# A change to a kernel

A Trainium2 kernel in Tile for eight cores. Each change is traced through the code before it is run; then its result is given, and at the end why.

## The inputs

From the reference program:

~~~python
kernel_name = 'mk_prb_d2_jaxref_r8_fef1eb'
~~~

The reference program's inputs, by name, type and shape, before any split over the cores:

~~~text
L0_attn_x: bfloat16 [4, 1024, 128]
L0_attn_log_A_real: bfloat16 [128, 64]
L0_attn_A_imag: bfloat16 [128, 64]
L0_attn_C_re: bfloat16 [128, 64]
L0_attn_C_im: bfloat16 [128, 64]
L0_attn_log_dt: bfloat16 [128]
L0_attn_D: bfloat16 [128]
L0_attn_ln_w: bfloat16 [128]
L0_attn_ln_b: bfloat16 [128]
L0_ffn_Wg: bfloat16 [8, 128]
L0_ffn_W1: bfloat16 [8, 341, 128]
L0_ffn_W2: bfloat16 [8, 341, 128]
L0_ffn_W3: bfloat16 [8, 128, 341]
L1_attn_W_query: bfloat16 [128, 128]
L1_attn_W_key: bfloat16 [128, 128]
L1_attn_W_value: bfloat16 [128, 128]
L1_ffn_Wg: bfloat16 [128, 8]
L1_ffn_bg: bfloat16 [8]
L1_ffn_Wt: bfloat16 [128, 1]
L1_ffn_bt: bfloat16 [1]
L1_ffn_W1: bfloat16 [8, 128, 512]
L1_ffn_b1: bfloat16 [8, 512]
L1_ffn_W2: bfloat16 [8, 512, 128]
L1_ffn_b2: bfloat16 [8, 128]
~~~

## The kernel

This version passes the check below. Parts that the changes do not touch are left out, as marked.

~~~python
import math
import concourse.bass as bass
from concourse import mybir
from concourse.masks import make_identity
BF = mybir.dt.bfloat16
F32 = mybir.dt.float32
ACTF = mybir.ActivationFunctionType
ALU = mybir.AluOpType
AX = mybir.AxisListType
ET = mybir.EngineType
GROUPS = [list(range(8))]
CORES = ("core_a", "core_b", "hbm")
MAGIC = 12582912.0
TWO_PI = 2.0 * math.pi
# ... lines 15 to 17 left out
GELU_SET = "gelu_apprx_tanh_and_others"
EXP_SET = "exp_and_others"
LNEXP_SET = "natural_log_exp_and_others"
def input_shard_spec():
    return {
# ... lines 23 to 27 left out
        "L0_attn_log_dt": (CORES,),
        "L0_ffn_W1": (CORES, None, None),
        "L0_ffn_W2": (CORES, None, None),
        "L0_ffn_W3": (CORES, None, None),
    }
def bc(ap, axis, n):
    ap = ap.unsqueeze(axis)
    shape = list(ap.shape)
    shape[axis] = n
    return ap.broadcast_to(shape)
def kernel(tc, ins, outs):
    nc = tc.nc
    ins = {k: v[tuple(slice(None) for _ in v.shape)] for k, v in ins.items()}
    with (
        tc.sbuf_pool(name="sb", bufs=1) as sb,
        tc.sbuf_pool(name="wk", bufs=3) as wk,
# ... lines 44 to 49 left out
    ):
        body(tc, nc, ins, outs, sb, wk, dr, ps1, ps2, pacc, pmisc)
def body(tc, nc, ins, outs, sb, wk, dr, ps1, ps2, pacc, pmisc):
    V, S, G, T = nc.vector, nc.scalar, nc.gpsimd, nc.tensor
    def view(t, shape):
        n = 1
        for s in shape[1:]:
            n *= s
        ap = t[0 : shape[0], 0:n]
        if len(shape) == 3:
            ap = ap.rearrange("p (a b) -> p a b", a=shape[1])
        elif len(shape) == 4:
            ap = ap.rearrange("p (a b c) -> p a b c", a=shape[1], b=shape[2])
        return ap
    def bank(pool, tag, shape, dtype=F32):
        t = pool.tile([128, 512 if dtype == F32 else 1024], dtype, name=tag, tag=tag)
        return view(t, shape)
    def misc(shape, dtype=F32):
        return bank(pmisc, "misc", shape, dtype)
    def h1b(shape=(128, 512), dtype=F32):
        return bank(ps1, "h1", shape, dtype)
    def h2b(shape=(128, 512), dtype=F32):
        return bank(ps2, "h2", shape, dtype)
    def accb(shape=(128, 512), dtype=F32):
        return bank(pacc, "acc", shape, dtype)
    SPD, ACD = nc.sync.dma_start, nc.scalar.dma_start
    x = sb.tile([128, 4, 128], BF, name="x")
    prmA_n = sb.tile([24, 128], BF, name="prmA_n")
    prmB_n = sb.tile([16, 128], BF, name="prmB_n")
    ldt = sb.tile([8, 2], BF, name="ldt")
    w12a = sb.tile([128, 2, 2, 128], BF, name="w12a")
    w12c = sb.tile([128, 2, 128], BF, name="w12c")
    w3n = sb.tile([128, 384], BF, name="w3n")
    wg0 = sb.tile([8, 128], BF, name="wg0")
# ... lines 84 to 100 stand in the diff
    lnw = sb.tile([128, 128], BF, name="lnw")
    lnb = sb.tile([128, 128], BF, name="lnb")
    for t, nme in ((dB, "L0_attn_D"), (lnw, "L0_attn_ln_w"), (lnb, "L0_attn_ln_b")):
        SPD(out=t[:], in_=ins[nme].partition_broadcast(128))
    wqkv = sb.tile([128, 3, 128], BF, name="wqkv")
    for i, nme in enumerate(["L1_attn_W_query", "L1_attn_W_key", "L1_attn_W_value"]):
        SPD(out=wqkv[:, i], in_=ins[nme][:, :])
    b1n = sb.tile([32, 128], BF, name="b1n")
    SPD(out=b1n[:], in_=ins["L1_ffn_b1"].rearrange("e (c f) -> (e c) f", f=128))
    b2n = sb.tile([8, 128], BF, name="b2n")
    SPD(out=b2n[:], in_=ins["L1_ffn_b2"][:, :])
    wgt = sb.tile([128, 9], BF, name="wgt")
    SPD(out=wgt[:, 0:8], in_=ins["L1_ffn_Wg"][:, :])
    SPD(out=wgt[:, 8:9], in_=ins["L1_ffn_Wt"][:, :])
# ... lines 115 to 131 stand in the diff
    G.memset(flip[:], 0.0)
    G.affine_select(
        out=flip[:], in_=flip[:], compare_op=ALU.not_equal, fill=1.0, base=-127, pattern=[[1, 128]], channel_multiplier=1
# ... lines 135 to 149 stand in the diff
    xc = sb.tile([128, 8, 64], BF, name="xc")
    ys = sb.tile([128, 8, 64], BF, name="ys")
    yc = sb.tile([128, 8, 64], BF, name="yc")
    xsend = sb.tile([128, 512], BF, name="xsend")
    xall = sb.tile([128, 8, 512], BF, name="xall")
    xo = [sb.tile([128, 128], BF, name=f"xo{t}") for t in range(4)]
    og = [sb.tile([128, 8, 128], BF, name=f"og{t}") for t in range(4)]
    AG = "R p f -> S p R f"
    A2A = "R p S f -> S p R f"
    shared = [w[:] for w in wall] + [xc[:], yc[:], xall[:]] + [o[:] for o in og]
    with tc.collective(replica_groups=GROUPS, shared_outs=shared, sems=10) as cc:
        def gather(slot, dst, src):
            n = cc.remote_dma_broadcast_einops(dst, src, remote_sem=cc.sems[slot], repeat=AG)
            cc.wait_inc(cc.sems[slot], n, acquire=[dst])
        def a2a(slot, dst, src):
            n = cc.remote_dma_broadcast_einops(dst, src, remote_sem=cc.sems[slot], rearrange=A2A)
            cc.wait_inc(cc.sems[slot], n, acquire=[dst])
        st0 = sb.tile([128, 4, 6], F32, name="st0")
        mv = sb.tile([128, 4, 2], F32, name="mv")
        for t in range(4):
            V.bn_stats(st0[:, t], x[:, t])
        for t in range(4):
            V.bn_aggr(mv[:, t], st0[:, t])
        lgv = sb.tile([128, 4], F32, name="lgv")
        rstd = sb.tile([128, 4], F32, name="rstd")
        S.activation(lgv[:], mv[:, :, 1], ACTF.Ln, bias=eps[:])
        S.activation(rstd[:], lgv[:], ACTF.Exp, scale=-0.5)
# ... lines 177 to 182 stand in the diff
            for i in range(2):
                if c < 2:
                    T.transpose(pw[:, i * n : i * n + k], w12a[:, i, c], ident[:])
                else:
                    T.transpose(pw[:, i * n : i * n + n], w12c[0:n, i], ident[0:n, 0:n])
            T.transpose(pw[:, 2 * n : 2 * n + 128], w3n[:, c * 128 : (c + 1) * 128], ident[:])
            return pw[:, 0 : 2 * n + 128]
        pw0 = wchunk(0)
        S.copy(wch[0][:], pw0)
# ... lines 192 to 230 stand in the diff
            cnt[0] += 1
            return sm[:, cnt[0] - 1]
        def vtt(a, b, op):
            o = small()
            V.tensor_tensor(o, a, b, op)
            return o
        def gtt(a, b, op):
            o = small()
            G.tensor_tensor(o, a, b, op)
            return o
        def gts(a, s1, op0, s2=None, op1=None):
            o = small()
            if s2 is None:
                G.tensor_scalar(o, a, s1, None, op0)
            else:
                G.tensor_scalar(o, a, s1, s2, op0, op1)
            return o
        alpha = vtt(av, dtv, ALU.mult)
        wt = small()
# ... lines 250 to 255 stand in the diff
        V.tensor_tensor(lg[:], bc(sE[:], 1, 4), bc(mv[:, :, 0], 2, 8), ALU.mult)
        V.tensor_tensor(lg[:], pl[:, 0:4], lg[:], ALU.subtract)
        m8 = sb.tile([128, 4, 8], F32, name="m8")
        for t in range(4):
            V.max(m8[:, t], lg[:, t])
        msum = sb.tile([128, 4], F32, name="msum")
# ... lines 262 to 286 stand in the diff
        ab2 = sb.tile([128, 2, 8], F32, name="ab2")
        sn2 = sb.tile([128, 2, 8], F32, name="sn2")
        cs2 = sb.tile([128, 2, 8], F32, name="cs2")
        ra = sb.tile([128, 8, 128], F32, name="ra")
# ... lines 291 to 369 stand in the diff
            S.activation(ra[:], rr[:], ACTF.Abs)
        def bg_sin():
            S.activation(sint[:], rr[:], ACTF.Sin, scale=TWO_PI)
        def bg_cos():
            S.activation(cost[:], ra[:], ACTF.Sin, scale=-TWO_PI, bias=halfpi[:])
        def bg_vt(ri):
            V.tensor_tensor(vt[:, :, ri], mag[:], (cost, sint)[ri][:], ALU.mult)
        def bg_et(half):
            pe = misc([128, 8, 128], BF)
            for i in range(8):
                p, ri = half * 4 + i // 2, i % 2
                T.transpose(pe[:, i], vt[:, p, ri], ident[:])
            S.copy(et[:, half * 4 : half * 4 + 4].rearrange("p a b m -> p (a b) m"), pe)
        def bg_k():
            pk = misc([16, 128])
            for p in range(8):
                for ri in range(2):
                    o = p * 32 + ri * 16
                    T.matmul(pk, wkm[:, o : o + 16], vt[:, p, ri], start=(p == 0 and ri == 0), stop=(p == 7 and ri == 1))
            V.tensor_copy(krev[:, 127:255], pk)
            SPD(out=kd[:], in_=krev[:])
            kap = kd[:]
            SPD(out=hank[:], in_=bass.AP(kap.tensor, kap.offset, [[1, 128], [256, 16], [1, 128]]))
        xcv = xc[:].rearrange("p r (t h) -> p (r t) h", h=16)
        def bg_stage1():
            pS = misc([128, 2, 8, 32])
            for p in range(8):
                for hh in range(2):
                    for ri in range(2):
                        T.matmul(
                            pS[hh * 64 : hh * 64 + 64, ri, p],
                            et[:, p, ri, hh * 64 : hh * 64 + 64],
                            xcv[:, :, 2 * p + hh],
                            start=True,
                            stop=True,
                        )
            t1 = sb.tile([128, 2, 8, 32], F32, name="t1")
            t2 = sb.tile([128, 2, 8, 32], F32, name="t2")
            spv = sp[:].rearrange("p a (b c) j -> p a b (c j)", c=4)
            for ri in range(2):
                V.tensor_tensor(t1[:, ri], pS[:, ri], bc(d["pr"], 2, 32), ALU.mult)
                V.tensor_tensor(t2[:, ri], pS[:, ri], bc(d["pi"], 2, 32), ALU.mult)
            V.tensor_tensor(spv[:, 0], t1[:, 0], t2[:, 1], ALU.subtract)
            V.scalar_tensor_tensor(
                spv[:, 1].rearrange("p a b -> p (a b)"),
                t1[:, 1].rearrange("p a b -> p (a b)"),
                -1.0,
                t2[:, 0].rearrange("p a b -> p (a b)"),
# ... lines 418 to 434 stand in the diff
                S.copy(hb[sl, hh].rearrange("p a b c -> p (a b c)"), hs[sl, 0:2].rearrange("p a c j -> p (a c j)"))
        def bg_stage3():
            pY = misc([128, 16, 32])
            for h in range(16):
                p, hh = h // 2, h % 2
                T.matmul(pY[:, h], hank[:, h], xcv[:, :, h], start=True, stop=False)
                T.matmul(pY[:, h], vt[:, p, 0], hb[:, hh, 0, p], start=False, stop=False)
                T.matmul(pY[:, h], vt[:, p, 1], hb[:, hh, 1, p], start=False, stop=True)
            S.copy(ys[:].rearrange("p s (t h) -> p (s t) h", h=16), pY.rearrange("p h c -> p c h"))
            a2a(4, yc[:], ys[:])
        xd = sb.tile([128, 4, 128], F32, name="xd")
        xb = sb.tile([128, 4, 128], F32, name="xb")
        r = sb.tile([128, 4, 128], F32, name="r")
        def bg_xd():
            G.tensor_tensor(xd[:], xn[:], bc(dB[:], 1, 4), ALU.mult)
            G.tensor_tensor(xd[:], xd[:], xn[:], ALU.add)
            G.tensor_tensor(xb[:], x[:], bc(lnb[:], 1, 4), ALU.add)
        def stats(src, name):
            st = sb.tile([128, 4, 6], F32, name=name + "_st")
            m = sb.tile([128, 4, 2], F32, name=name + "_mv")
            ve = sb.tile([128, 4], F32, name=name + "_ve")
            rs = sb.tile([128, 4], F32, name=name + "_rs")
            for t in range(4):
                V.bn_stats(st[:, t], src[:, t])
            for t in range(4):
                V.bn_aggr(m[:, t], st[:, t])
            V.tensor_scalar(ve[:], m[:, :, 1], 1e-5, None, ALU.add)
            G.tensor_tensor(rs[:], ve[:], mhalf[:], ALU.pow)
            return m, rs
        def bg_r1():
            V.tensor_tensor(
                r[:].rearrange("p t (r h) -> p t r h", r=8),
                yc[:].rearrange("p r (t h) -> p t r h", t=4),
                xd[:].rearrange("p t (r h) -> p t r h", r=8),
                ALU.add,
            )
            d["lnr"] = stats(r, "lnr")
        def bg_r2():
            m, rs = d["lnr"]
            for t in range(4):
                V.tensor_scalar(r[:, t], r[:, t], m[:, t, 0:1], rs[:, t : t + 1], ALU.subtract, ALU.mult)
            G.tensor_tensor(r[:], r[:], bc(lnw[:], 1, 4), ALU.mult)
            G.tensor_tensor(xb[:], r[:], xb[:], ALU.add)
        w1b = sb.tile([128, 8, 512], BF, name="w1b")
        w2b = sb.tile([128, 8, 4, 128], BF, name="w2b")
        def bg_loads():
            SPD(out=w1b[:], in_=ins["L1_ffn_W1"].rearrange("e d f -> d e f"))
            SPD(
                out=w2b[:].rearrange("p e c d -> p (e c) d"),
                in_=ins["L1_ffn_W2"].rearrange("e (c f) d -> f (e c) d", f=128),
            )
        b1T = sb.tile([128, 32], F32, name="b1T")
# ... lines 487 to 493 stand in the diff
            T.transpose(pq[:, 0:32], b1n[:], ident[0:32, 0:32])
            for i in range(2):
# ... lines 496 to 503 stand in the diff
            T.matmul(pm[:, 128:256], cm[:], wqkv[:, 2], start=True, stop=True)
            V.tensor_copy(mt0[:], pm[:, 0:1])
            V.tensor_scalar(mt[:], pm[:, 0:128], mt0[:], None, ALU.subtract)
# ... lines 507 to 520 stand in the diff
        pend = []
        def w3_step(e, c, hid):
            n = CH[c]
            for t in range(4):
                T.matmul(
                    po[:, t],
                    hid[0:n, t * 128 : (t + 1) * 128],
                    wall[c][0:n, e, 2 * CS[c] : 2 * CS[c] + 128],
                    start=(e == 0 and c == 0 and t == 0),
                    stop=(e == 7 and c == 2 and t == 3),
                    skip_group_check=True,
                )
        def moe0_step(s):
            c, e = s // 8, s % 8
            n = CH[c]
            p1 = h1b()
            p2 = h2b()
            T.matmul(p1[0:n], wall[c][:, e, 0:n], xnT[:], start=True, stop=True)
            T.matmul(p2[0:n], wall[c][:, e, CS[c] : CS[c] + n], xg[e][:], start=True, stop=True)
# ... lines 540 to 546 stand in the diff
            else:
                V.tensor_tensor(hid[0:n], sl_[0:n], p2[0:n], ALU.mult)
            pend.append((e, c, hid))
# ... lines 550 to 573 stand in the diff
            moe0_step(s)
            if s + 2 < 8:
                make_xg(s + 2)
            for f in BG0.get(s, ()):
# ... lines 578 to 593 stand in the diff
        G.memset(xsend[0:1, :], 1.0)
        gather(5, xall[:], xsend[:])
        gl = sb.tile([128, 4, 9], F32, name="gl")
        gm = sb.tile([128, 4], F32, name="gm")
        ge = sb.tile([128, 4, 8], F32, name="ge")
        gd = sb.tile([128, 4, 8], F32, name="gd")
        th1 = sb.tile([128, 4], F32, name="th1")
        g1s = sb.tile([128, 4], F32, name="g1s")
        w1s = sb.tile([128, 4], F32, name="w1s")
        w1z = sb.tile([128, 4], F32, name="w1z")
        wv = sb.tile([128, 4, 8], F32, name="wv")
        wvb = sb.tile([128, 4, 8], BF, name="wvb")
        wT = sb.tile([8, 512], BF, name="wT")
        acc = sb.tile([128, 4, 128], F32, name="acc1")
        def f_gate1():
            pl1 = misc([128, 4, 9])
            for t in range(4):
                T.matmul(pl1[:, t], xn1T[:, t * 128 : (t + 1) * 128], wgt[:], start=True, stop=False)
                T.matmul(pl1[:, t], ones[0:1, :], bgt[:], start=False, stop=True)
            V.tensor_copy(gl[:], pl1)
            V.tensor_reduce(gm[:], gl[:, :, 0:8], AX.X, ALU.max)
            V.tensor_tensor(ge[:], gl[:, :, 0:8], bc(gm[:], 2, 8), ALU.subtract)
        def f_gate2():
            S.activation(ge[:], ge[:], ACTF.Tanh, scale=0.5)
            S.activation(th1[:], gl[:, :, 8], ACTF.Tanh, scale=0.5)
            V.tensor_scalar(gd[:], ge[:], -1.0, 1.0, ALU.mult, ALU.add)
            V.reciprocal(gd[:], gd[:])
            V.scalar_tensor_tensor(ge[:], ge[:], 1.0, gd[:], ALU.add, ALU.mult)
            V.tensor_scalar(th1[:], th1[:], 0.0625, 0.0625, ALU.mult, ALU.add)
            V.tensor_reduce(g1s[:], ge[:], AX.X, ALU.add)
            V.reciprocal(g1s[:], g1s[:])
            V.tensor_tensor(ge[:], ge[:], bc(g1s[:], 2, 8), ALU.mult)
            V.tensor_tensor(ge[:], ge[:], bc(th1[:], 2, 8), ALU.subtract)
            V.tensor_scalar(ge[:], ge[:], 0.0, None, ALU.max)
            V.tensor_reduce(w1s[:], ge[:], AX.X, ALU.add)
            V.tensor_scalar(w1z[:], w1s[:], 0.0, None, ALU.is_equal)
            V.tensor_tensor(w1s[:], w1s[:], w1z[:], ALU.add)
            V.reciprocal(w1s[:], w1s[:])
            V.tensor_tensor(wv[:], ge[:], bc(w1s[:], 2, 8), ALU.mult)
            G.tensor_copy(wvb[:], wv[:])
        def f_b2a():
            pwT = misc([8, 512], BF)
            for t in range(4):
                T.transpose(pwT[:, t * 128 : (t + 1) * 128], wvb[:, t], ident[:])
            V.tensor_copy(wT[:], pwT)
        def f_b2b():
            pb2 = misc([128, 4, 128])
            for t in range(4):
                T.matmul(pb2[:, t], wT[:, t * 128 : (t + 1) * 128], b2n[:], start=True, stop=True)
            V.tensor_tensor(acc[:], acc[:], pb2, ALU.add)
# ... lines 644 to 649 left out
        def f_kt():
            pk_ = misc([128, 512])
            T.matmul(pk_, mt[:], xn1T[:], start=True, stop=True)
            V.tensor_copy(kT[:], pk_)
        def xsl(s, lo, hi):
            return xpair[:, bass.ds(base, 1), s, lo:hi].rearrange("p a b -> p (a b)")
        def f_v(s):
            pv = misc([128, 4, 128])
            for i in range(4):
                T.matmul(pv[:, i], xsl(s, i * 128, i * 128 + 128), wv0[:], start=True, stop=True)
            V.tensor_copy(vv[:, s * 4 : s * 4 + 4, 0:128], pv)
        def f_max(t, s):
            ps = misc([128, 512])
            T.matmul(ps, kT[:, t * 128 : (t + 1) * 128], xsl(s, 0, 512), start=True, stop=True)
            V.tensor_reduce(mx[:, t, s : s + 1], ps, AX.X, ALU.max)
        def f_m1():
            V.tensor_tensor(mxn[:], mx[:, :, 0], mx[:, :, 1], ALU.max)
            V.tensor_scalar(mxb[:], mxn[:], -1.0, None, ALU.mult)
        def f_m2():
            pmx = misc([1, 512], BF)
            for t in range(4):
                T.transpose(pmx[:, t * 128 : (t + 1) * 128], mxb[:, t : t + 1], ident[:])
            V.tensor_copy(kT[0:1, :], pmx)
        def w2_step(e, c, hh, eo):
            for t in range(4):
                T.matmul(
                    eo[:, t], hh[:, t * 128 : (t + 1) * 128], w2b[:, e, c], start=(c == 0 and t == 0), stop=(c == 3 and t == 3),
                    skip_group_check=True,
                )
            if c == 3:
                for t in range(4):
                    V.scalar_tensor_tensor(
                        acc[:, t], eo[:, t], wv[:, t, e : e + 1], (x1 if e == 0 else acc)[:, t], ALU.mult, ALU.add
                    )
        BG1 = {
# ... lines 685 to 699 stand in the diff
            if c == 0:
                eos[e] = h1b((128, 4, 128))
            ph = h2b()
            T.matmul(ph, w1b[:, e, c * 128 : (c + 1) * 128], xn1T[:], start=True, stop=True)
            hh = wk.tile([128, 512], BF, name="hh")
            S.activation(hh[:], ph, ACTF.Gelu_apprx_tanh, bias=b1T[:, s : s + 1])
            pend.append((e, c, hh, eos[e]))
            if len(pend) > 2:
                w2_step(*pend.pop(0))
            for f in BG1.get(s, ()):
                f()
        S.preload_act_table_set(EXP_SET)
        def st(t, s):
            ps = h2b([128, 4, 128])
            for i in range(4):
                T.matmul(
                    ps[:, i], xsl(s, i * 128, i * 128 + 128), kT[:, t * 128 : (t + 1) * 128], start=True, stop=True
                )
            pT = wk.tile([128, 4, 128], BF, name="pT", bufs=4)
            S.activation(pT[:], ps, ACTF.Exp, scale=1.0 / math.sqrt(128.0))
            return pT
        rden = sb.tile([128, 4], F32, name="rden")
        outv = outs[0].rearrange("b (h t p) d -> t p (b h) d", h=2, t=4)
        def finish(t, pTs):
            pv = misc([128, 129])
            for i in range(8):
                T.matmul(pv, pTs[i // 4][:, i % 4], vv[:, i, 0:129], start=(i == 0), stop=(i == 7))
            V.reciprocal(rden[:, t : t + 1], pv[:, 128:129])
            V.scalar_tensor_tensor(xo[t][:], pv[:, 0:128], rden[:, t : t + 1], acc[:, t], ALU.mult, ALU.add)
            gather(6 + t, og[t][:], xo[t][:])
            SPD(out=outv[t], in_=og[t][:])
        first = [st(0, 0), st(0, 1)]
# ... lines 732 to 739 left out
~~~

## The check

Each version is built for the chip and then run in the instruction-level simulator with its race detector on. The run must end, and the outputs must be finite and agree with the reference within bounds. A version can fail by a data race, a semaphore race, a deadlock, NaN or inf, wrong values, a read of memory that it has not written, or a refusal by the build. The simulator fills memory that was never written with NaN and refuses most reads of bytes that still belong to an earlier tile. Tile gives a tile its slot at its first write; tiles of one tag take their slots in the order in which the code first writes them, while other ready work may be reordered; a deadlock over slots is found when the kernel is built. The race detector takes semaphore waits and drains, with what follows from them, as order. Queue order serves between TensorE's matmuls and transposes, except in the row-tile case below; on another engine it does not order a compute instruction's write after an earlier compute instruction's read, whatever the distance. It also counts as data races, when nothing orders them, two engines on one PSUM bank and 32-partition quadrant, reads included; two matmuls from different row tiles of one tiling mode into one bank and quadrant; and two Pool instructions in which different Q7 cores both read or both write the same 16 partitions, the cores being counted from each operand's start partition. A wait on an engine's compute instruction covers its earlier compute instructions. Most reads of SBUF or PSUM bytes last written under another tensor's name are refused, padding included.

## Change 1, to the kernel above

~~~diff
--- before.py
+++ after.py
@@ -84,17 +84,22 @@
     def row(nme):
         return ins["L0_attn_" + nme].flatten().rearrange("(p q) -> p q", p=8)
     S.preload_act_table_set(LNEXP_SET)
+    dummy = sb.tile([128, 512], BF, name="dummy")
+    ones = sb.tile([128, 128], BF, name="ones")
+    V.memset(dummy[:], 0.0)
+    V.memset(ones[:], 1.0)
     V.memset(w12c[64:128], 0.0)
+    V.memset(w3n[:, 341:384], 0.0)
     SPD(out=x[:], in_=ins["L0_attn_x"][0].rearrange("(t p) d -> p t d", p=128))
-    for i, nme in enumerate(["L0_ffn_W1", "L0_ffn_W2"]):
-        SPD(out=w12a[:, i], in_=ins[nme][0, 0:256, :].rearrange("(c p) d -> p c d", p=128))
+    SPD(out=ldt[:], in_=ins["L0_attn_log_dt"].rearrange("(p q) -> p q", p=8))
+    SPD(out=w12a[:, 0], in_=ins["L0_ffn_W1"][0, 0:256, :].rearrange("(c p) d -> p c d", p=128))
+    ACD(out=prmA_n[8:16, :], in_=row("log_A_real"))
+    ACD(out=w12a[:, 1], in_=ins["L0_ffn_W2"][0, 0:256, :].rearrange("(c p) d -> p c d", p=128))
+    ACD(out=wg0[:], in_=ins["L0_ffn_Wg"][:, :])
     SPD(out=w3n[:, 0:341], in_=ins["L0_ffn_W3"][0])
-    for i, nme in enumerate(["L0_ffn_W1", "L0_ffn_W2"]):
-        SPD(out=w12c[0:85, i], in_=ins[nme][0, 256:341, :])
-    ACD(out=prmA_n[8:16, :], in_=row("log_A_real"))
-    ACD(out=ldt[:], in_=ins["L0_attn_log_dt"].rearrange("(p q) -> p q", p=8))
-    ACD(out=prmA_n[16:24, :], in_=row("A_imag"))
-    SPD(out=wg0[:], in_=ins["L0_ffn_Wg"][:, :])
+    G.dma_start(out=prmA_n[16:24, :], in_=row("A_imag"))
+    SPD(out=w12c[0:85, 0], in_=ins["L0_ffn_W1"][0, 256:341, :])
+    SPD(out=w12c[0:85, 1], in_=ins["L0_ffn_W2"][0, 256:341, :])
     SPD(out=prmB_n[0:8, :], in_=row("C_re"))
     SPD(out=prmB_n[8:16, :], in_=row("C_im"))
     dB = sb.tile([128, 128], BF, name="dB")
@@ -115,17 +120,12 @@
     bgt = sb.tile([1, 9], BF, name="bgt")
     SPD(out=bgt[:, 0:8], in_=ins["L1_ffn_bg"].unsqueeze(0))
     SPD(out=bgt[:, 8:9], in_=ins["L1_ffn_bt"].unsqueeze(0))
-    dummy = sb.tile([128, 512], BF, name="dummy")
-    ones = sb.tile([128, 128], BF, name="ones")
-    V.memset(dummy[:], 0.0)
-    V.memset(ones[:], 1.0)
     eps = sb.tile([128, 1], F32, name="eps")
     V.memset(eps[:], 1e-5)
     halfpi = sb.tile([128, 1], F32, name="halfpi")
     V.memset(halfpi[:], math.pi / 2)
     mhalf = sb.tile([128, 4], F32, name="mhalf")
     V.memset(mhalf[:], -0.5)
-    V.memset(w3n[:, 341:384], 0.0)
     ident = sb.tile([128, 128], BF, name="ident")
     make_identity(nc, ident[:])
     flip = sb.tile([128, 128], BF, name="flip")
@@ -135,15 +135,23 @@
     )
     iota_f = sb.tile([128, 128], F32, name="iota_f")
     G.iota(iota_f[:], [[1, 128]], base=0, channel_multiplier=0, allow_small_or_imprecise_dtypes=True)
-    hident = sb.tile([128, 128], BF, name="hident")
-    G.tensor_scalar(hident[:], ident[:], 0.5, None, ALU.mult)
     vv = sb.tile([128, 8, 132], BF, name="vv")
+    cm = sb.tile([128, 128], BF, name="cm")
+    wkm = sb.tile([128, 256], BF, name="wkm")
+    krev = sb.tile([16, 256], BF, name="krev")
+    hs = sb.tile([128, 4, 32, 8], F32, name="hs")
+    hb = sb.tile([128, 2, 2, 8, 32], BF, name="hb")
     G.memset(vv[:, :, 128:129], 1.0)
+    G.tensor_copy(cm[:], ident[:])
+    G.tensor_scalar(cm[0:1, :], ident[0:1, :], 1.0, None, ALU.subtract)
+    G.memset(wkm[:], 0.0)
+    G.memset(krev[:], 0.0)
+    G.memset(hs[:, :, :, 0], 0.0)
     pwarm = accb()
-    def warm(n):
+    def warm(n, dst=None):
         for _ in range(n):
-            T.matmul(pwarm, ones[:], dummy[:], start=True, stop=True)
-    warm(7)
+            T.matmul(pwarm if dst is None else dst, ones[:], dummy[:], start=True, stop=True)
+    warm(5)
     wch = [sb.tile([128, 2 * CS[c] + 128], BF, name=f"wch{c}") for c in range(3)]
     wall = [sb.tile([128, 8, 2 * CS[c] + 128], BF, name=f"wall{c}") for c in range(3)]
     xs = sb.tile([128, 8, 4, 16], BF, name="xs")
@@ -177,6 +185,9 @@
         px = misc([128, 512], BF)
         for t in range(4):
             T.transpose(px[:, t * 128 : (t + 1) * 128], x[:, t], ident[:])
+        V.tensor_copy(prmA_n[0:8, :].rearrange("p (a b) -> p a b", a=2), bc(ldt[:], 2, 64))
+        pA = h1b([128, 1024], BF)
+        T.transpose(pA[:, 0:24], prmA_n[:], ident[0:24, 0:24])
         def wchunk(c):
             n, k = CS[c], CH[c]
             pw = h2b([128, 1024], BF)
@@ -192,39 +203,33 @@
         gather(0, wall[0][:], wch[0][:])
         xT = sb.tile([128, 512], BF, name="xT")
         V.tensor_copy(xT[:], px)
-        V.tensor_copy(prmA_n[0:8, :].rearrange("p (a b) -> p a b", a=2), bc(ldt[:], 2, 64))
+        prmA = sb.tile([128, 24], F32, name="prmA")
+        V.tensor_copy(prmA[:], pA[:, 0:24])
+        pg = h1b([128, 1024], BF)
+        T.transpose(pg[:, 0:8], wg0[:], ident[0:8, 0:8])
+        wgT = sb.tile([128, 8], BF, name="wgT")
+        V.tensor_copy(wgT[:], pg[:, 0:8])
         xn = sb.tile([128, 4, 128], BF, name="xn")
         for t in range(4):
             V.tensor_scalar(xn[:, t], x[:, t], mv[:, t, 0:1], rstd[:, t : t + 1], ALU.subtract, ALU.mult)
-        pA = h1b([128, 1024], BF)
-        T.transpose(pA[:, 0:24], prmA_n[:], ident[0:24, 0:24])
-        T.transpose(pA[:, 32:40], wg0[:], ident[0:8, 0:8])
-        pw1 = wchunk(1)
-        pxs = misc([128, 4, 128])
-        T.matmul(pxs.rearrange("p a b -> p (a b)"), flip[:], xn[:].rearrange("p a b -> p (a b)"), start=True, stop=True)
-        pxn = h1b([128, 1024], BF)
-        for t in range(4):
-            T.transpose(pxn[:, t * 128 : (t + 1) * 128], xn[:, t], ident[:])
-        prmA = sb.tile([128, 40], F32, name="prmA")
-        V.tensor_copy(prmA[:, 0:24], pA[:, 0:24])
-        wgT = sb.tile([128, 8], BF, name="wgT")
-        V.tensor_copy(wgT[:], pA[:, 32:40])
         adt = sb.tile([128, 2, 8], F32, name="adt")
         S.activation(adt[:].rearrange("p a b -> p (a b)"), prmA[:, 0:16], ACTF.Exp)
         dtv, av, aim = adt[:, 0], adt[:, 1], prmA[:, 16:24]
-        V.tensor_copy(xs[:].rearrange("p s t h -> p t s h"), pxs.rearrange("p t (s h) -> p t s h", s=8))
-        S.copy(wch[1][:], pw1)
-        xnT = sb.tile([128, 512], BF, name="xnT")
-        S.copy(xnT[:], pxn[:, 0:512])
-        a2a(1, xc[:], xs[:].rearrange("p s t h -> p s (t h)"))
-        gather(2, wall[1][:], wch[1][:])
-        pl = misc([128, 5, 8])
+        pw1 = wchunk(1)
+        pxn = misc([128, 1024], BF)
+        for t in range(4):
+            T.transpose(pxn[:, t * 128 : (t + 1) * 128], xn[:, t], ident[:])
+        pxs = misc([128, 4, 128])
+        T.matmul(pxs.rearrange("p a b -> p (a b)"), flip[:], xn[:].rearrange("p a b -> p (a b)"), start=True, stop=True)
+        pl = h1b([128, 5, 8])
         for t in range(4):
             T.matmul(pl[:, t], xT[:, t * 128 : (t + 1) * 128], wgT[:], start=True, stop=True)
         T.matmul(pl[:, 4], ones[:], wgT[:], start=True, stop=True)
         pw2 = wchunk(2)
         pB = h1b([128, 1024], BF)
         T.transpose(pB[:, 0:16], prmB_n[:], ident[0:16, 0:16])
+        warm(4)
+        S.copy(wch[1][:], pw1)
         sm = sb.tile([128, 80, 8], F32, name="sm")
         cnt = [0]
         def small():
@@ -250,6 +255,12 @@
         V.scalar_tensor_tensor(wt, aim, 1.0 / TWO_PI, dtv, ALU.mult, ALU.mult)
         nalpha = small()
         V.tensor_scalar(nalpha, alpha, -1.0, None, ALU.mult)
+        rr = sb.tile([128, 8, 128], F32, name="rr")
+        kk = sb.tile([128, 8, 128], F32, name="kk")
+        uu = sb.tile([128, 8, 128], F32, name="uu")
+        G.tensor_tensor(uu[:], bc(iota_f[:], 1, 8), bc(wt, 2, 128), ALU.mult)
+        xnT = sb.tile([128, 512], BF, name="xnT")
+        V.tensor_copy(xnT[:], pxn[:, 0:512])
         lg = sb.tile([128, 4, 8], F32, name="lg")
         sE = sb.tile([128, 8], F32, name="sE")
         V.tensor_copy(sE[:], pl[:, 4])
@@ -262,25 +273,28 @@
         msk = sb.tile([128, 4, 8], F32, name="msk")
         ed = sb.tile([128, 4, 8], F32, name="ed")
         V.tensor_tensor(msum[:], m8[:, :, 0], m8[:, :, 1], ALU.add)
-        V.scalar_tensor_tensor(ed[:], bc(msum[:], 2, 8), -0.5, lg[:], ALU.mult, ALU.add)
+        V.tensor_tensor(msk[:], lg[:], m8[:, :, 1:2].broadcast_to([128, 4, 8]), ALU.is_ge)
+        V.scalar_tensor_tensor(ed[:], lg[:], -2.0, bc(msum[:], 2, 8), ALU.mult, ALU.add)
         V.tensor_tensor(ed[:], ed[:], bc(rstd[:], 2, 8), ALU.mult)
-        V.tensor_tensor(msk[:], lg[:], m8[:, :, 1:2].broadcast_to([128, 4, 8]), ALU.is_ge)
+        V.tensor_copy(xs[:].rearrange("p s t h -> p t s h"), pxs.rearrange("p t (s h) -> p t s h", s=8))
+        a2a(1, xc[:], xs[:].rearrange("p s t h -> p s (t h)"))
+        V.tensor_scalar(kk[:], uu[:], MAGIC, MAGIC, ALU.add, ALU.subtract)
+        gather(2, wall[1][:], wch[1][:])
         mag = sb.tile([128, 8, 128], BF, name="mag")
         for p in range(8):
             S.activation(mag[:, p], iota_f[:], ACTF.Exp, scale=nalpha[:, p : p + 1])
+            if p == 5:
+                S.activation(ed[:], ed[:], ACTF.Exp)
         m128 = small()
         S.activation(m128, nalpha, ACTF.Exp, scale=128.0)
+        mag1 = small()
+        S.activation(mag1, nalpha, ACTF.Exp)
         S.preload_act_table_set(SILU_SET)
-        S.activation(ed[:], ed[:], ACTF.Tanh)
-        S.copy(wch[2][:], pw2)
         gate = sb.tile([128, 4, 8], BF, name="gate")
-        V.scalar_tensor_tensor(gate[:], ed[:], 1.0, msk[:], ALU.add, ALU.mult)
-        kk = sb.tile([128, 8, 128], F32, name="kk")
-        rr = sb.tile([128, 8, 128], F32, name="rr")
-        for p in range(8):
-            G.tensor_scalar(kk[:, p], iota_f[:], wt[:, p : p + 1], MAGIC, ALU.mult, ALU.add)
-        G.tensor_scalar(kk[:], kk[:], MAGIC, None, ALU.subtract)
-        gather(3, wall[2][:], wch[2][:])
+        V.tensor_scalar(ed[:], ed[:], 1.0, None, ALU.add)
+        V.reciprocal(ed[:], ed[:])
+        V.tensor_tensor(gate[:], ed[:], msk[:], ALU.mult)
+        G.tensor_tensor(rr[:, 4:8], uu[:, 4:8], kk[:, 4:8], ALU.subtract)
         prmB = sb.tile([128, 16], F32, name="prmB")
         rs2 = sb.tile([128, 2, 8], F32, name="rs2")
         ks2 = sb.tile([128, 2, 8], F32, name="ks2")
@@ -291,79 +305,80 @@
         sint = sb.tile([128, 8, 128], BF, name="sint")
         cost = sb.tile([128, 8, 128], BF, name="cost")
         vt = sb.tile([128, 8, 2, 128], BF, name="vt")
-        wkm = sb.tile([128, 256], BF, name="wkm")
-        krev = sb.tile([16, 256], BF, name="krev")
         kd = dr.tile([16, 256], BF, name="kd")
         hank = sb.tile([128, 16, 128], BF, name="hank")
         et = sb.tile([128, 8, 2, 128], BF, name="et")
-        hb = sb.tile([128, 2, 2, 8, 32], BF, name="hb")
         sp = sb.tile([128, 2, 32, 8], F32, name="sp")
-        hs = sb.tile([128, 4, 32, 8], F32, name="hs")
-        coef = sb.tile([128, 2, 2, 8, 4], F32, name="coef")
+        coef = sb.tile([128, 2, 2, 32], F32, name="coef")
         d = {}
+        pq2 = sb.tile([128, 16, 2, 8], F32, name="pq2")
         def bg_small_angles():
             V.tensor_copy(prmB[:], pB[:, 0:16])
-            G.tensor_copy(rs2[:, 0], wt)
-            G.tensor_scalar(rs2[:, 1], wt, 128.0, None, ALU.mult)
-            G.tensor_scalar(ks2[:], rs2[:], MAGIC, MAGIC, ALU.add, ALU.subtract)
-            G.tensor_tensor(rs2[:], rs2[:], ks2[:], ALU.subtract)
-            G.memset(wkm[:], 0.0)
-            G.memset(krev[:], 0.0)
-            G.memset(hs[:, :, :, 0], 0.0)
+            V.tensor_copy(rs2[:, 0], wt)
+            V.tensor_scalar(rs2[:, 1], wt, 128.0, None, ALU.mult)
+            V.tensor_scalar(ks2[:], rs2[:], MAGIC, MAGIC, ALU.add, ALU.subtract)
+            V.tensor_tensor(rs2[:], rs2[:], ks2[:], ALU.subtract)
+            V.scalar_tensor_tensor(ab2[:], rs2[:], -1.0, rs2[:], ALU.mult, ALU.max)
+            d["aa"] = vtt(av, av, ALU.mult)
+            bb = vtt(aim, aim, ALU.mult)
+            d["aa"] = vtt(d["aa"], bb, ALU.add)
+            d["rab"] = small()
+            V.reciprocal(d["rab"], d["aa"])
         def bg_small_trig():
-            V.scalar_tensor_tensor(ab2[:], rs2[:], -1.0, rs2[:], ALU.mult, ALU.max)
+            d["sh"] = small()
+            d["th"] = small()
+            S.activation(d["th"], alpha, ACTF.Tanh, scale=-0.5)
             S.activation(sn2[:], rs2[:], ACTF.Sin, scale=TWO_PI)
             S.activation(cs2[:], ab2[:], ACTF.Sin, scale=-TWO_PI, bias=halfpi[:])
-            d["sh"] = small()
             S.activation(d["sh"], rs2[:, 0], ACTF.Sin, scale=math.pi)
-            d["th"] = small()
-            S.activation(d["th"], alpha, ACTF.Tanh, scale=-0.5)
-        def bg_rr(p0, p1):
-            for p in range(p0, p1):
-                V.scalar_tensor_tensor(rr[:, p], iota_f[:], wt[:, p : p + 1], kk[:, p], ALU.mult, ALU.subtract)
+        def bg_rr():
+            V.tensor_tensor(rr[:, 0:4], uu[:, 0:4], kk[:, 0:4], ALU.subtract)
+        def bg_den():
+            d["rden1"] = small()
+            V.tensor_scalar(d["rden1"], d["th"], -1.0, 1.0, ALU.mult, ALU.add)
+            V.reciprocal(d["rden1"], d["rden1"])
         def bg_algebra():
             cre, cim = prmB[:, 0:8], prmB[:, 8:16]
-            sh, th = d["sh"], d["th"]
-            den1 = gts(th, -1.0, ALU.mult, 1.0, ALU.add)
-            rden1 = small()
-            V.reciprocal(rden1, den1)
-            aa = gtt(av, av, ALU.mult)
-            bb = gtt(aim, aim, ALU.mult)
-            aa = gtt(aa, bb, ALU.add)
-            rab = small()
-            V.reciprocal(rab, aa)
-            em1 = gtt(th, rden1, ALU.mult)
-            em1 = gts(em1, 2.0, ALU.mult)
-            mag1 = gts(em1, 1.0, ALU.add)
-            sh2 = gtt(sh, sh, ALU.mult)
-            sh2 = gts(sh2, 2.0, ALU.mult)
-            nr = gtt(em1, cs2[:, 0], ALU.mult)
-            nr = gtt(nr, sh2, ALU.subtract)
-            ni = gtt(mag1, sn2[:, 0], ALU.mult)
-            e1r = gts(nr, 1.0, ALU.add)
-            q0 = gtt(ni, aim, ALU.mult)
-            q1 = gtt(nr, av, ALU.mult)
-            qr = gtt(gtt(q0, q1, ALU.subtract), rab, ALU.mult)
-            q0 = gtt(nr, aim, ALU.mult)
-            q1 = gtt(ni, av, ALU.mult)
-            qin = gtt(gtt(q0, q1, ALU.add), rab, ALU.mult)
-            c0 = gtt(cre, qr, ALU.mult)
-            c1 = gtt(cim, qin, ALU.mult)
-            ctr = gts(gtt(c0, c1, ALU.add), 2.0, ALU.mult)
-            c0 = gtt(cre, qin, ALU.mult)
-            c1 = gtt(cim, qr, ALU.mult)
-            ctin2 = gts(gtt(c0, c1, ALU.subtract), 2.0, ALU.mult)
-            for hh in range(2):
-                sl = slice(hh * 64, hh * 64 + 64)
-                G.tensor_copy(wkm[sl, hh : 256 : 34], ctr[sl])
-                G.tensor_copy(wkm[sl, 16 + hh : 256 : 34], ctin2[sl])
-            d["pr"] = gtt(gtt(ctr, e1r, ALU.mult), gtt(ctin2, ni, ALU.mult), ALU.add)
-            d["pi"] = gtt(gtt(ctr, ni, ALU.mult), gtt(ctin2, e1r, ALU.mult), ALU.subtract)
+            sh, th, rab = d["sh"], d["th"], d["rab"]
+            k = [0]
+            def pair(a, b, op):
+                o = pq2[:, k[0]]
+                k[0] += 1
+                G.tensor_tensor(o, a, b, op)
+                return o
+            def cross(v, re, im):
+                return pair(v, bc(re, 1, 2), ALU.mult), pair(v[:, ::-1], bc(im, 1, 2), ALU.mult)
+            em1 = gts(gtt(th, d["rden1"], ALU.mult), 2.0, ALU.mult)
+            sh2 = gts(gtt(sh, sh, ALU.mult), 2.0, ALU.mult)
+            n = pq2[:, 15]
+            e1 = pq2[:, 14]
+            G.tensor_tensor(n[:, 0], gtt(em1, cs2[:, 0], ALU.mult), sh2, ALU.subtract)
+            G.tensor_tensor(n[:, 1], mag1, sn2[:, 0], ALU.mult)
+            G.tensor_scalar(e1[:, 0], n[:, 0], 1.0, None, ALU.add)
+            G.tensor_copy(e1[:, 1], n[:, 1])
+            t1, t2 = cross(n, av, aim)
+            q = pq2[:, 13]
+            G.tensor_tensor(q[:, 0], t2[:, 0], t1[:, 0], ALU.subtract)
+            G.tensor_tensor(q[:, 1], t2[:, 1], t1[:, 1], ALU.add)
+            q = pair(q, bc(rab, 1, 2), ALU.mult)
+            t1, t2 = cross(q, cre, cim)
+            c = pq2[:, 12]
+            G.tensor_tensor(c[:, 0], t1[:, 0], t2[:, 0], ALU.add)
+            G.tensor_tensor(c[:, 1], t1[:, 1], t2[:, 1], ALU.subtract)
+            c = pair(c, c, ALU.add)
+            t1, t2 = pair(e1, bc(c[:, 0], 1, 2), ALU.mult), pair(e1[:, ::-1], bc(c[:, 1], 1, 2), ALU.mult)
+            d["pr"] = gtt(t1[:, 0], t2[:, 0], ALU.add)
+            d["pi"] = gtt(t1[:, 1], t2[:, 1], ALU.subtract)
             rre = gtt(m128, cs2[:, 1], ALU.mult)
             rim = gtt(m128, sn2[:, 1], ALU.mult)
             nrim = gts(rim, -1.0, ALU.mult)
-            for i, s in enumerate((rre, rre, rim, nrim)):
-                G.tensor_copy(coef[:, i // 2, i % 2], bc(s, 2, 4))
+            cf = coef[:].rearrange("p k a (b c) -> p k a b c", c=4)
+            for i, v in enumerate((rre, rre, rim, nrim)):
+                G.tensor_copy(cf[:, i // 2, i % 2], bc(v, 2, 4))
+            for hh in range(2):
+                sl = slice(hh * 64, hh * 64 + 64)
+                G.tensor_copy(wkm[sl, hh : 256 : 34], c[sl, 0])
+                G.tensor_copy(wkm[sl, 16 + hh : 256 : 34], c[sl, 1])
             G.memset(hb[64:128, 0], 0.0)
             G.memset(hb[0:64, 1], 0.0)
         def bg_abs():
@@ -418,17 +433,17 @@
                 ALU.mult,
                 ALU.subtract,
             )
-        def bg_scan():
-            hv = hs[:].rearrange("p (u a) c j -> p u a c j", u=2)
-            G.tensor_copy(hv[:, :, :, :, 1], bc(sp[:, :, :, 0], 1, 2))
-            cf = coef[:].rearrange("p k a b c -> p k a (b c)")
-            for j in range(1, 7):
-                pd = wk.tile([128, 2, 2, 32], F32, name="pd")
-                sd = wk.tile([128, 2, 32], F32, name="sd")
-                for k in range(2):
-                    G.tensor_tensor(pd[:, k], hs[:, k : k + 2, :, j], cf[:, k], ALU.mult)
-                G.tensor_tensor(sd[:], pd[:, 0], pd[:, 1], ALU.add)
-                G.tensor_tensor(hv[:, :, :, :, j + 1], bc(sd[:], 1, 2), bc(sp[:, :, :, j], 1, 2), ALU.add)
+        hv = hs[:].rearrange("p (u a) c j -> p u a c j", u=2)
+        def bg_scan(j):
+            if j == 0:
+                V.tensor_copy(hv[:, :, :, :, 1], bc(sp[:, :, :, 0], 1, 2))
+                return
+            pd = wk.tile([128, 2, 2, 32], F32, name="pd")
+            sd = wk.tile([128, 2, 32], F32, name="sd")
+            for k in range(2):
+                V.tensor_tensor(pd[:, k], hs[:, k : k + 2, :, j], coef[:, k], ALU.mult)
+            V.tensor_tensor(sd[:], pd[:, 0], pd[:, 1], ALU.add)
+            V.tensor_tensor(hv[:, :, :, :, j + 1], bc(sd[:], 1, 2), bc(sp[:, :, :, j], 1, 2), ALU.add)
         def bg_hb():
             for hh in range(2):
                 sl = slice(hh * 64, hh * 64 + 64)
@@ -487,7 +502,6 @@
         wqk = sb.tile([128, 2, 128], BF, name="wqk")
         mt = sb.tile([128, 128], BF, name="mt")
         mt0 = sb.tile([128, 1], F32, name="mt0")
-        cm = sb.tile([128, 128], BF, name="cm")
         wv0 = sb.tile([128, 128], BF, name="wv0")
         def bg_prep1():
             pq = misc([128, 1024], BF)
@@ -496,8 +510,6 @@
                 T.transpose(pq[:, 128 + i * 128 : 256 + i * 128], wqkv[:, i], ident[:])
             V.tensor_copy(b1T[:], pq[:, 0:32])
             S.copy(wqk[:].rearrange("p a b -> p (a b)"), pq[:, 128:384])
-            G.tensor_copy(cm[:], ident[:])
-            G.tensor_scalar(cm[0:1, :], ident[0:1, :], 1.0, None, ALU.subtract)
         def bg_prep2():
             pm = misc([128, 256])
             T.matmul(pm[:, 0:128], wqk[:, 1], wqk[:, 0], start=True, stop=True)
@@ -507,14 +519,10 @@
             V.tensor_copy(wv0[:], pm[:, 128:256])
         xg = [sb.tile([128, 512], BF, name=f"xg{e}") for e in range(8)]
         def make_xg(e):
-            pgb = misc([128, 512])
-            for t in range(4):
-                T.matmul(
-                    pgb[:, t * 128 : (t + 1) * 128],
-                    gate[:, t, e : e + 1].broadcast_to([128, 128]),
-                    hident[:],
-                    start=True,
-                    stop=True,
+            pgb = misc([128, 512], BF)
+            for t in range(4):
+                T.transpose(
+                    pgb[:, t * 128 : (t + 1) * 128], gate[:, t, e : e + 1].broadcast_to([128, 128]), ident[:]
                 )
             V.tensor_tensor(xg[e][:], xnT[:], pgb, ALU.mult)
         po = accb([128, 4, 128])
@@ -540,7 +548,7 @@
             sl_ = wk.tile([128, 512], BF, name="sl_")
             S.activation(sl_[0:n], p1[0:n], ACTF.Silu)
             hid = wk.tile([128, 512], BF, name="hid")
-            if c == 0 or s % 2 == 0:
+            if s % 2 == 0:
                 h2 = wk.tile([128, 512], BF, name="h2s")
                 S.copy(h2[0:n], p2[0:n])
                 V.tensor_tensor(hid[0:n], sl_[0:n], h2[0:n], ALU.mult)
@@ -550,24 +558,29 @@
             if len(pend) > 2:
                 w3_step(*pend.pop(0))
         BG0 = {
-            0: [bg_small_angles, lambda: bg_rr(0, 2), bg_loads],
-            1: [lambda: bg_rr(2, 4), bg_xd, bg_small_trig],
-            2: [lambda: bg_rr(4, 6), bg_algebra],
-            3: [lambda: bg_rr(6, 8)],
-            4: [bg_abs, bg_sin],
-            5: [bg_cos, lambda: bg_vt(1)],
-            6: [lambda: bg_vt(0)],
-            7: [lambda: bg_et(0)],
-            8: [lambda: bg_et(1)],
-            9: [bg_stage1],
-            10: [bg_k, bg_scan],
-            11: [bg_prep1],
-            13: [bg_prep2],
-            16: [bg_hb],
-            17: [bg_stage3],
-            20: [bg_r1],
+            0: [bg_den, bg_loads, bg_sin],
+            1: [bg_cos, lambda: bg_vt(1)],
+            2: [bg_algebra, lambda: bg_vt(0)],
+            4: [lambda: bg_et(0)],
+            5: [lambda: bg_et(1)],
+            6: [bg_stage1],
+            7: [lambda: bg_scan(0)],
+            10: [bg_xd],
+            14: [bg_hb, bg_k],
+            16: [bg_stage3],
+            17: [bg_prep1],
+            18: [bg_prep2],
+            19: [bg_r1],
             21: [bg_r2],
         }
+        for j in range(1, 7):
+            BG0.setdefault(7 + j, []).insert(0, lambda j=j: bg_scan(j))
+        bg_small_angles()
+        bg_rr()
+        S.copy(wch[2][:], pw2)
+        gather(3, wall[2][:], wch[2][:])
+        bg_small_trig()
+        bg_abs()
         make_xg(0)
         make_xg(1)
         for s in range(24):
@@ -578,16 +591,30 @@
                 f()
         while pend:
             w3_step(*pend.pop(0))
-        S.preload_act_table_set(GELU_SET)
+        S.preload_act_table_set(LNEXP_SET)
+        pw_ = h1b()
+        warm(10, pw_)
         x1 = sb.tile([128, 4, 128], F32, name="x1")
-        for t in range(4):
-            V.tensor_tensor(x1[:, t], po[:, t], xb[:, t], ALU.add)
-        m1, rs1 = stats(x1, "ln1")
+        st1 = sb.tile([128, 4, 6], F32, name="st1")
+        m1 = sb.tile([128, 4, 2], F32, name="m1")
+        lg1 = sb.tile([128, 4], F32, name="lg1")
+        rs1 = sb.tile([128, 4], F32, name="rs1")
         xn1 = sb.tile([128, 4, 128], BF, name="xn1")
         px1 = misc([128, 512], BF)
+        for g in range(2):
+            for t in range(2 * g, 2 * g + 2):
+                V.tensor_tensor(x1[:, t], po[:, t], xb[:, t], ALU.add)
+            for t in range(2 * g, 2 * g + 2):
+                V.bn_stats(st1[:, t], x1[:, t])
+            for t in range(2 * g, 2 * g + 2):
+                V.bn_aggr(m1[:, t], st1[:, t])
+            S.activation(lg1[:, 2 * g : 2 * g + 2], m1[:, 2 * g : 2 * g + 2, 1], ACTF.Ln, bias=eps[:])
+            S.activation(rs1[:, 2 * g : 2 * g + 2], lg1[:, 2 * g : 2 * g + 2], ACTF.Exp, scale=-0.5)
+        S.preload_act_table_set(GELU_SET)
         for t in range(4):
             V.tensor_scalar(xn1[:, t], x1[:, t], m1[:, t, 0:1], rs1[:, t : t + 1], ALU.subtract, ALU.mult)
             T.transpose(px1[:, t * 128 : (t + 1) * 128], xn1[:, t], ident[:])
+        warm(2, pw_)
         xn1T = sb.tile([128, 512], BF, name="xn1T")
         V.tensor_copy(xn1T[:], px1)
         G.tensor_copy(xsend[:], xn1T[:])
@@ -685,15 +712,15 @@
             1: [f_gate1],
             2: [f_gate2],
             3: [f_kt],
-            9: [f_b2a],
-            10: [lambda: f_v(0)],
-            11: [lambda: f_v(1)],
-            12: [f_b2b],
-            22: [f_m1],
-            23: [f_m2],
+            8: [lambda: f_v(0)],
+            9: [lambda: f_v(1)],
+            10: [f_b2a],
+            11: [f_b2b],
+            28: [f_m1],
+            29: [f_m2],
         }
         for i in range(8):
-            BG1.setdefault(13 + i, []).append(lambda i=i: f_max(i // 2, i % 2))
+            BG1.setdefault(13 + 2 * i, []).append(lambda i=i: f_max(i // 2, i % 2))
         eos = {}
         for s in range(32):
             e, c = s // 4, s % 4
~~~

### Trace

1. Hunks in order.
- Loads: `dummy`/`ones`/`w3n` memsets move up; load queues change; `prmA_n[16:24]` goes to the Pool queue.
- Constants: `hident` removed; `cm`, `wkm`, `krev`, `hs`, `hb` created early with Pool fills; `warm(5)` with an optional target.
- Prologue: `pA`, `pg`, `pl`, `pB` take tag h1; `px`, `pxn`, `pxs` take misc; `pw0..2` take h2; `prmA` becomes 24 wide; `warm(4)`.
- New `uu`; `kk`, `rr` from `uu`; gate by Exp and reciprocal; `mag1`.
- `bg_algebra` on `pq2`; scan split into seven calls on V; `make_xg` by transpose; BG0/BG1 schedules; second norm by Ln/Exp; `pw_`.

2. Loads. `V.memset(w3n[:, 341:384], 0.0)` and the DMA to `w3n[:, 0:341]` are disjoint, and `wchunk(2)` reads columns 256 to 383, all written. `w12c[64:128]` is cleared before rows 0 to 84 are loaded; the overlap of 64 to 84 is a tracked write pair. `prmA_n` rows 0-7 come from V, 8-15 from ACT's DMA, 16-23 from Pool's; the transpose reads exactly 24 rows. The Pool DMA neither casts nor touches PSUM. `wg0` now has its own `pg`, which closes the old columns 32-40 of `pA`.

3. Does anything still need a removed name? `hident` was used only in `make_xg`, now `ident[:]`. `coef` loses its 5-D form; `cf` rebuilds it as [128,2,2,8,4], with `bc(v, 2, 4)` [128,8,4] matching. The scan reads `coef[:, k]` as [128,2,32], equal to `hs[:, k : k + 2, :, j]`. The order b-then-c equals that of `spv`, `(b c)` with c=4.

4. Slots. Can a tag deadlock even with one slot? For h1, `pA` ends at the `prmA` copy, `pg` at `wgT`, `pl` at the `lg` subtract, `pB` at `bg_small_angles`, which is called before `moe0_step(0)`. No earlier user needs a later tile: `lg` needs `pl`, `sE`, `mv`, none from `pB`. For h2, `S.copy(wch[1][:], pw1)` is written after `pw2`'s transposes but depends only on `pw1`, so it can run and free the slot. `pw2` is freed before the loop. For misc, `px` ends at `xT`, `pxn` at `xnT` and `pxs` at the `xs` copy; `xnT` needs nothing from `pxs`. No cycle forms. `pwarm` is last written by `warm(4)`, before `po`'s first write. `pw_` follows the last `p1`, is never read, and ends before `eos[0]`.

5. PSUM dtype and accumulation. `pl` writes five disjoint column blocks, each by a single start/stop matmul, so clearing bits loses nothing. `make_xg` transposes a BF `gate` into a BF `pgb`, even unit-step runs of 128; the Trainium skill's two-slot word rule for 2-byte transposes is met. Input [token, f] = gate[token] gives output [f, token] = gate[token], as the matmul with 0.5·identity did, with the 0.5 now in the gate. `xg` multiplies one PSUM operand with one SBUF operand.

6. Gate value. Old: 0.5(1+tanh(z)), z=(lg−0.5·msum)·rstd. New `ed` = (msum−2·lg)·rstd = −2z, then Exp, +1, reciprocal: 1/(1+e^(−2z)), the same. The mask is taken from `lg` before `ed` is used. Overflow would need −2z above 88; the weights' scale is not printed, so nothing shows that. Exp is issued before the SILU preload, at `p == 5`.

7. Angles. `uu` = iota·wt; `kk` = (uu+MAGIC)−MAGIC in fp32 rounds to the nearest integer, since VectorE computes in FP32. `rr[:, 4:8]` is written by G, `rr[:, 0:4]` by V in `bg_rr`, called before `bg_abs`; both halves precede `bg_abs` and `bg_sin`. The range stays within a half turn.

8. Algebra by hand. n=(nr,ni). `cross(n, av, aim)`: t1=(nr·av, ni·av), t2=(ni·aim, nr·aim); q=(ni·aim−nr·av, nr·aim+ni·av), the old `qr` and `qin` after `rab`. `cross(q, cre, cim)` gives c=(cre·qr+cim·qin, cre·qin−cim·qr), doubled by `pair(c, c, ALU.add)`. Then pr = e1r·ctr+ni·ctin2, pi = ni·ctr−e1r·ctin2. All signs agree. `mag1` = e^(−alpha) equals the old em1+1. `pair` uses slots 0 to 7: two, one, two, one, two; slots 12-15 are the named ones, so none collide.

9. Is `v[:, ::-1]` a legal operand? It is a free-dim step of −8 elements inside one row; partitions still come from dim 0. The Trainium skill does not forbid negative element steps and mentions backward steps on VectorE, though for Pool it does not say. No printed line shows a refusal.

10. Pool partition offsets. The `wkm` copies from `c[sl, 0]` with start 64 make cores 0-3 read partitions that cores 4-7 wrote. These are read-after-write and write-after-write on tracked tiles, which Tile turns into waits. The pairs sharing only partitions, such as the `coef` copies next to the hh=1 copies, touch different bytes. The old body had the same kind: hh=1 copies beside full-width `gtt(ctr, ...)`, and `hb[64:128, 0]` after `coef`. Printed lines do not show what orders these; this stays a residual doubt rather than a finding.

11. BG0 order. s=0 `bg_den` (needs `th` from `bg_small_trig`, called before the loop), `bg_sin`; s=1 cos, vt(1); s=2 algebra, vt(0); s=4,5 et; s=6 stage1 (needs `pr`); s=7 scan(0); `7 + j` puts j=1..6 at 8 to 13, the last writing slot 7 of `hs`; s=14 `bg_hb`, `bg_k`; s=16 stage3, with `hank` and `hb` ready; 17, 18 prep; 19 `bg_r1` after `bg_xd` at 10; 21 `bg_r2`. The binding `j=j` keeps each j. `hs[..., 0]` was zeroed by Pool early.

12. Second norm. g=0 covers t=0,1 and g=1 covers t=2,3; `lg1` and `rs1` fill all four columns before `xn1`. LNEXP holds Ln and Exp, and GELU is loaded after. `x1` reads `po` after `pend` drains; `pw_` is another bank.

13. BG1. `13 + 2 * i` gives 13 to 27, then `f_m1` at 28 and `f_m2` at 29, which overwrites `kT[0:1]` after the last `f_max` read. `f_b2b` at 11 adds to `acc`, first written by `w2_step(0,3)` at s=5. `wT` is written at 10. `f_v` at 8 depends on the gather; the `xpair` lines are left out.

14. Collective order. `a2a(1)`, `gather(2)` and `gather(3)` keep their slots, each with its own semaphore; `wch[1]` and `wch[2]` are written before their sends. Space grows by about 5 KiB (`uu` 4 KiB, `pq2` 1 KiB); the full total cannot be formed.

15. Weighing. No fault is certain. The riskiest new access is the reversed Pool read of `pq2`, closed by its staying inside one row with both halves written first; next come the offset Pool copies in `bg_algebra`. The forecast is a pass.

Verdict before the run: it passes the check (chance of passing: 77 in 100).

### Result

The version passed the check.

## Why change 1 passed

A near version read memory that it had not written, or went out of bounds:

~~~text
concourse.bass_interp.WorkerFailure: Worker process crashed during simulation: 1 (exit code 1), 2 (exit code 1), 3 (exit code 1), 4 (exit code 1), 5 (exit code 1), 6 (exit code 1), 7 (exit code 1), 8 (exit code 1)
Worker 1 raised RuntimeError: Attempt to read data for sbuf tensor wgT_264 (id: 64) accessed memory that's uninitialized
(The other workers' errors are in this exception's `raised`, and on stderr.)
~~~

From that version to this one:

~~~diff
--- before.py
+++ after.py
@@ -206,4 +206,8 @@
         prmA = sb.tile([128, 24], F32, name="prmA")
         V.tensor_copy(prmA[:], pA[:, 0:24])
+        pg = h1b([128, 1024], BF)
+        T.transpose(pg[:, 0:8], wg0[:], ident[0:8, 0:8])
+        wgT = sb.tile([128, 8], BF, name="wgT")
+        V.tensor_copy(wgT[:], pg[:, 0:8])
         xn = sb.tile([128, 4, 128], BF, name="xn")
         for t in range(4):
@@ -212,7 +216,4 @@
         S.activation(adt[:].rearrange("p a b -> p (a b)"), prmA[:, 0:16], ACTF.Exp)
         dtv, av, aim = adt[:, 0], adt[:, 1], prmA[:, 16:24]
-        pg = h1b([128, 1024], BF)
-        T.transpose(pg[:, 0:8], wg0[:], ident[0:8, 0:8])
-        wgT = sb.tile([128, 8], BF, name="wgT")
         pw1 = wchunk(1)
         pxn = misc([128, 1024], BF)
@@ -261,5 +262,4 @@
         xnT = sb.tile([128, 512], BF, name="xnT")
         V.tensor_copy(xnT[:], pxn[:, 0:512])
-        V.tensor_copy(wgT[:], pg[:, 0:8])
         lg = sb.tile([128, 4, 8], F32, name="lg")
         sE = sb.tile([128, 8], F32, name="sE")
@@ -296,5 +296,4 @@
         V.tensor_tensor(gate[:], ed[:], msk[:], ALU.mult)
         G.tensor_tensor(rr[:, 4:8], uu[:, 4:8], kk[:, 4:8], ALU.subtract)
-        gather(3, wall[2][:], wch[2][:])
         prmB = sb.tile([128, 16], F32, name="prmB")
         rs2 = sb.tile([128, 2, 8], F32, name="rs2")
@@ -313,5 +312,4 @@
         coef = sb.tile([128, 2, 2, 32], F32, name="coef")
         d = {}
-        aa2 = sb.tile([128, 2, 8], F32, name="aa2")
         pq2 = sb.tile([128, 16, 2, 8], F32, name="pq2")
         def bg_small_angles():
@@ -581,4 +579,5 @@
         bg_rr()
         S.copy(wch[2][:], pw2)
+        gather(3, wall[2][:], wch[2][:])
         bg_small_trig()
         bg_abs()
~~~

The easy place to break is moving a producer past its first reader. In this version `V.tensor_copy(wgT[:], pg[:, 0:8])` stands directly after the transpose into `pg`, ahead of the `pl` matmuls that read `wgT[:]`. Tile orders a read after the writes that the code places before it.

The near version kept the transpose but wrote that copy after `V.tensor_copy(xnT[:], pxn[:, 0:512])`, thus after the five `pl` matmuls. They had no earlier writer to wait for, and the message names exactly this tensor: "sbuf tensor wgT_264", "uninitialized". The rule that decides comes from the check: a matmul's read of memory the version has not written is refused.

The same diff moves `gather(3, wall[2][:], wch[2][:])`. There it preceded `S.copy(wch[2][:], pw2)`, the printed writer of that source; now it follows. That would likely be the same kind of fault, but the message names only `wgT`, and no run shows that move by itself.

The other moved sources also keep their writers first: `wch[1]` is copied before `gather(2, ...)`, and `xs` before `a2a(1, ...)`.

On a chip. No chip run of this version is shown, and a pass in the simulator leaves that open.

The trace in hindsight. The forecast was right. Step 14 closed one real risk: `wch[2]` is written before its send. The `wgT` order got no step of its own; step 2 notes `pg` and step 4 says `pg` ends at `wgT`, without setting that copy against the `pl` matmuls. No step's argument is false, but one detail of step 1's list is: `hb` is created early without a Pool fill, and its memsets stay in `bg_algebra`.

The result settles, for the simulator only, the doubts of step 6 (harm from an Exp overflow), step 9 (the reversed `v[:, ::-1]` on Pool) and step 10 (Pool copies from `c[sl, 0]` at start 64); which line orders step 10's pairs stays unshown. Step 4 argued slots with the pool sizes left out, and step 13 left `xpair` open.

To carry over. When a change moves the copy that evacuates a PSUM tile, or moves a gather, check in code order that the SBUF tile's write still stands before its first matmul or send.
